# A change to a kernel

A Trainium2 kernel in raw Bass for eight cores. Each change is traced through the code before it is run; then its result is given, and at the end why.

## The inputs

From the reference program:

~~~python
kernel_name = 'mk_seq_preln_d1_jaxref_2048_50e964'
def setup_inputs(seed: int = 0):
    np.random.seed(seed)
    _w = jnp.asarray
    def _L0_attn_setup():
        import jax, jax.numpy as jnp
        import numpy as np
        EPS = 1e-06
        def rms_norm(x, weight):
            xf = x.astype(jnp.float32)
            normed = xf * jax.lax.rsqrt(jnp.mean(xf * xf, axis=-1, keepdims=True) + EPS)
            return normed.astype(x.dtype) * weight
        B, S, E = (2, 4096, 2048)
        H, D, M = (16, 128, 1024)
        key = jax.random.key(seed)
        ks = jax.random.split(key, 8)
        std = 0.02
        return {'query_input': jax.random.normal(ks[0], (B, S, E), dtype=jnp.float32), 'W_in': jax.random.normal(ks[1], (H * D, E), dtype=jnp.float32) * std, 'W_q': jax.random.normal(ks[2], (D, D), dtype=jnp.float32) * std, 'W_k': jax.random.normal(ks[3], (D, D), dtype=jnp.float32) * std, 'W_v': jax.random.normal(ks[4], (D, D), dtype=jnp.float32) * std, 'stored_patterns': jax.random.normal(ks[5], (H, M, D), dtype=jnp.float32) * std, 'norm_query_w': jnp.ones((E,), dtype=jnp.float32), 'norm_retrieved_w': jnp.ones((H * D,), dtype=jnp.float32), 'beta': jnp.asarray(1.0, dtype=jnp.float32)}
    _L0_attn_in = _L0_attn_setup()
    def _L0_ffn_setup():
        import jax, jax.numpy as jnp
        import numpy as np
        HIDDEN = 2048
        INTER = 8192
        B, S = (4, 1024)
        def _qmatmul(x, w_int8, scale):
            y = jnp.einsum('bsh,ho->bso', x, w_int8.astype(x.dtype))
            return y * scale
        key = jax.random.key(seed)
        ks = jax.random.split(key, 7)
        x = jax.random.normal(ks[0], (B, S, HIDDEN), dtype=jnp.float32)
        w_gate = jax.random.randint(ks[1], (HIDDEN, INTER), -128, 128, dtype=jnp.int32).astype(jnp.int8)
        w_up = jax.random.randint(ks[2], (HIDDEN, INTER), -128, 128, dtype=jnp.int32).astype(jnp.int8)
        w_down = jax.random.randint(ks[3], (INTER, HIDDEN), -128, 128, dtype=jnp.int32).astype(jnp.int8)
        s_gate = jax.random.uniform(ks[4], (INTER,), dtype=jnp.float32) * 0.02 + 0.001
        s_up = jax.random.uniform(ks[5], (INTER,), dtype=jnp.float32) * 0.02 + 0.001
        s_down = jax.random.uniform(ks[6], (HIDDEN,), dtype=jnp.float32) * 0.02 + 0.001
        return {'x': x, 'w_gate': w_gate, 'w_up': w_up, 'w_down': w_down, 's_gate': s_gate, 's_up': s_up, 's_down': s_down}
    _L0_ffn_in = _L0_ffn_setup()
    _d = {
        "L0_attn_query_input": _L0_attn_in["query_input"],
        "L0_attn_W_in": _L0_attn_in["W_in"],
        "L0_attn_W_q": _L0_attn_in["W_q"],
        "L0_attn_W_k": _L0_attn_in["W_k"],
        "L0_attn_W_v": _L0_attn_in["W_v"],
        "L0_attn_stored_patterns": _L0_attn_in["stored_patterns"],
        "L0_attn_norm_query_w": _L0_attn_in["norm_query_w"],
        "L0_attn_norm_retrieved_w": _L0_attn_in["norm_retrieved_w"],
        "L0_attn_beta": _L0_attn_in["beta"],
        "L0_ffn_w_gate": _L0_ffn_in["w_gate"],
        "L0_ffn_w_up": _L0_ffn_in["w_up"],
        "L0_ffn_w_down": _L0_ffn_in["w_down"],
        "L0_ffn_s_gate": _L0_ffn_in["s_gate"],
        "L0_ffn_s_up": _L0_ffn_in["s_up"],
        "L0_ffn_s_down": _L0_ffn_in["s_down"],
    }
    _x0 = _d["L0_attn_query_input"]
    _d["L0_attn_query_input"] = jax.random.normal(jax.random.fold_in(jax.random.key(seed), 1), (2, 4096, 2048), dtype=_x0.dtype)
    del _x0
    return _d
~~~

## The kernel

This version passes the check below. Parts that the changes do not touch are left out, as marked.

~~~python
import numpy as np
from contextlib import ExitStack
import concourse.bass as bass
import concourse.mybir as mybir
from concourse.bass_utils import run_bass_kernel_spmd
F32 = mybir.dt.float32
BF16 = mybir.dt.bfloat16
I8 = mybir.dt.int8
I32 = mybir.dt.int32
U8 = mybir.dt.uint8
AF = mybir.ActivationFunctionType
ALU = mybir.AluOpType
NCORE = 8
T = 1024
NT = 8
HT = 512
E = 2048
EC = 16
H = 16
D = 128
M = 1024
MC = 8
II = 8192
IC = 64
NQ = 4
EPS_LN = 1e-5
EPS_RMS = 1e-6
# ... lines 28 to 32 left out
O_A = 84480
O_NS = 117248
O_PAT = 125440
O_FUSE = 0
O_SG = 131072
O_NQT = 133632
O_X = 166400
O_T3 = 182784
O_WR = 184832
O_W = 193024
ARENA = 209408
N_HALF = 14
class Lane:
    def __init__(self, sem):
        self.sem = sem
# ... lines 48 to 50 left out
    def wait(self, *toks):
        for tok in toks:
            if tok is None:
                continue
            sem, val = tok
            if self.seen.get(id(sem), 0) >= val:
                continue
            self.seen[id(sem)] = val
            self.ops.append(lambda En, s=sem, v=val: En.wait_ge(s, v))
    def do(self, fn, *toks):
        self.wait(*toks)
        self.ops.append(fn)
    def tick(self, fn, *toks):
        self.wait(*toks)
        self.n += 1
        self.ops.append(lambda En, fn=fn, s=self.sem: fn(En).then_inc(s, 1))
        return (self.sem, self.n)
class Slot:
    def __init__(self, sem):
        self.sem = sem
        self.n = 0
    def dma(self, lane, dst, src, *toks):
        lane.wait(*toks)
        self.n += 16
        lane.ops.append(lambda En, d=dst, s=src, h=self.sem: En.dma_start(out=d, in_=s).then_inc(h, 16))
        return (self.sem, self.n)
def _build_nc():
    nc = bass.Bass("TRN2", target_bir_lowering=False)
    def din(name, shape, dt):
        return nc.dram_tensor(name, shape, dt, kind="ExternalInput").ap()
    x_d = din("x", [NT, 128, E], F32)
    win_d = din("winT", [H, 128, E], F32)
    mats_d = din("mats", [128, 512], F32)
    cols_d = din("cols", [128, 1 + EC + 2 * IC], F32)
    patT_d = din("patT", [H, 128, M], F32)
    wr_d = din("wr", [128, E], F32)
    sd_d = din("sd", [128, E], F32)
    wg_d = din("wg", [IC, 128, E], I8)
    wu_d = din("wu", [IC, 128, E], I8)
    wd_d = din("wd", [NQ, 16, 128, E], I8)
    out_d = nc.dram_tensor("out", [NT, 128, E], F32, kind="ExternalOutput").ap()
    x1sp_d = nc.dram_tensor("x1sp", [NT, 128, E], F32, kind="ExternalOutput").ap()
    ctx = ExitStack()
    with ctx:
        def sb(name, cols, dt):
            return ctx.enter_context(nc.sbuf_tensor(name, [128, cols], dt))
        AR = sb("arena", ARENA, U8)
        ARb = AR.bitcast(BF16)
        ARf = AR.bitcast(F32)
        mats = sb("mats_s", 512, BF16)
        wk, wq, wvT, ident = [mats[:, i * 128:(i + 1) * 128] for i in range(4)]
        gm = wk
        flag = sb("flag_s", 1, I32)
        cols = sb("cols_s", 1 + EC + 2 * IC, F32)
        beta = cols[:, 0:1]
        nqw = cols[:, 1:1 + EC]
        sgc = cols[:, 1 + EC:1 + EC + IC]
        suc = cols[:, 1 + EC + IC:1 + EC + 2 * IC]
        bsig = sb("bsig_s", 1, F32)
        warm = sb("warm_s", 2, F32)
        rs = sb("rs_s", NT * H, F32)
        bns = sb("bns_s", 2 * 24, F32)
        mv1 = sb("mv1_s", NT * 2, F32)
# ... lines 114 to 119 stand in the diff
        ssq = sb("ssq_s", 3 * NT, F32)
        rq = sb("rq_s", NT, F32)
        mv2 = sb("mv2_s", NT * 2, F32)
        r2 = sb("r2_s", NT, F32)
        n2 = sb("n2_s", NT, F32)
        nwa = sb("nwa_s", 8, F32)
        nwb = sb("nwb_s", 8, F32)
        npa = sb("npa_s", 8, F32)
        npb = sb("npb_s", 8, F32)
        def bv(off, n):
            return ARb[:, off // 2: off // 2 + n]
        def fv(off, n):
            return ARf[:, off // 4: off // 4 + n]
        PS = ctx.enter_context(nc.psum_tensor("PS", [128, 4096], F32))
        PSb = PS.bitcast(BF16)
        def sem(name):
            return ctx.enter_context(nc.semaphore(name))
        pe = Lane(sem("pe"))
        act = Lane(sem("act"))
        dve = Lane(sem("dve"))
        pool = Lane(sem("pool"))
# ... lines 141 to 158 stand in the diff
        def layer(safe):
            bank_free = [[] for _ in range(8)]
            xb = [fv(O_X, 2048), fv(O_X + 8192, 2048), fv(O_A + 16384, 2048), fv(O_A + 24576, 2048)]
# ... lines 162 to 168 stand in the diff
            pj = [bv(O_PJ + i * 1024, 512) for i in range(2)]
            A = bv(O_A, NT * E)
            A3 = A.rearrange("p (j c) -> p j c", c=E)
            nqT = [bv(O_NQT + hf * 16384, 8192).rearrange("p (ec t) -> p ec t", t=HT) for hf in range(2)]
            x1T = nqT
            t3 = fv(O_T3, 512)
            aw = [fv(O_T3, 256), fv(O_T3 + 1024, 256)]
            wr = fv(O_WR, 2048)
# ... lines 177 to 187 stand in the diff
            t_ones = dve.tick(lambda En: En.memset(v3[:, :, D:VW], 1.0))
            slots = [(0, h) for h in range(H)]
            slots += [(1, h) for h in [H - 1] + list(range(8, H - 1)) + list(range(8))]
            NS = len(slots)
            w_heads = []
            w_index = []
            for hf, h in slots:
                if not w_heads or w_heads[-1] != h:
                    w_heads.append(h)
                w_index.append(len(w_heads) - 1)
            e_heads = []
            for hf, h in slots:
                if h not in e_heads:
                    e_heads.append(h)
            t_w = {}
            w_done = {}
            t_pat = {}
            pat_done = {}
            def load_w(n):
                if n < len(w_heads) and n not in t_w:
# ... lines 208 to 214 stand in the diff
                t_wr[1] = s_sc.dma(sp, cols[:, 1 + EC:], cols_d[:, 1 + EC:])
            def newton(dst, src, n, tok, eng):
                def op(f, e=eng):
                    def run():
                        tok[0] = e.tick(f, tok[0])
                    return run
                ops = [op(lambda En: En.tensor_scalar(dst.bitcast(I32), src.bitcast(I32), -0.5, 1597463007.0,
                                                      ALU.mult, ALU.add), dve)]
                if eng is dve:
                    ya, yb = nwa[:, 0:n], nwb[:, 0:n]
                    for _ in range(3):
                        ops += [op(lambda En: En.tensor_tensor(ya, dst, dst, ALU.mult)),
                                op(lambda En: En.scalar_tensor_tensor(yb, ya, -0.5, src, ALU.mult, ALU.mult)),
                                op(lambda En: En.scalar_tensor_tensor(dst, yb, 1.5, dst, ALU.add, ALU.mult))]
                else:
                    ya, yb = npa[:, 0:n], npb[:, 0:n]
                    for _ in range(3):
                        ops += [op(lambda En: En.tensor_tensor(ya, dst, dst, ALU.mult)),
                                op(lambda En: En.tensor_tensor(yb, ya, src, ALU.mult)),
                                op(lambda En: En.tensor_scalar(ya, yb, -0.5, 1.5, ALU.mult, ALU.add)),
                                op(lambda En: En.tensor_tensor(dst, ya, dst, ALU.mult))]
# ... lines 236 to 239 left out
            def moments(xt, k, mv, i0, i1, *toks):
                st = bns[:, k * 24:(k + 1) * 24]
                dve.wait(*toks)
                for i in range(i0, i1):
                    t = dve.tick(lambda En, i=i: En.bn_stats(st[:, i * 6:(i + 1) * 6],
                                                             xt[:, i * 512:(i + 1) * 512]))
                if i1 == 4:
                    t = dve.tick(lambda En: En.bn_aggr(mv, st), t)
                return t
            t_c1 = [None] * NT
# ... lines 250 to 260 stand in the diff
            def ln_shift(j, t):
                return dve.tick(lambda En: En.tensor_scalar(c1[:, 4 * j:4 * j + 1], mv1[:, 2 * j:2 * j + 1],
                                                            r1[:, 2 * j + 1:2 * j + 2], -1.0, ALU.mult, ALU.mult), t)
            t_ic2 = [None, None]
            c13 = c1[:].rearrange("p (j c) -> p j c", c=4)
            mv13 = mv1[:].rearrange("p (j c) -> p j c", c=2)
            r13 = r1[:].rearrange("p (j c) -> p j c", c=2)
            def ln_more(j, n):
                i = slice(j, j + n)
                dve.do(lambda En: En.scalar_tensor_tensor(c13[:, i, 1], mv13[:, i, 0], -1.0, r13[:, i, 0],
                                                          ALU.mult, ALU.mult), (dve.sem, dve.n))
                t = dve.tick(lambda En: En.tensor_scalar(c13[:, i, 2], r13[:, i, 0], 1.0, None, ALU.add))
                t = dve.tick(lambda En: En.reciprocal(ic2[:, i], c13[:, i, 2]), t)
                t_ic2[j // 4] = dve.tick(lambda En: En.scalar_tensor_tensor(e2[:, i], ic2[:, i], EPS_LN, ic2[:, i],
                                                                            ALU.mult, ALU.mult), t)
            t_half = {}
            def ln_apply(j, t_nb, parts=1):
                r, c = r1[:, 2 * j:2 * j + 2], c1[:, 4 * j:4 * j + 4]
                w = E // parts
                for i in range(parts):
                    cs = slice(i * w, (i + 1) * w)
                    t_nqs[j] = pool.tick(lambda En, cs=cs: En.tensor_scalar(ns[j % 2][:, cs], xb[j % 4][:, cs], r[:, 1:2],
                                                                            c[:, 0:1], ALU.mult, ALU.add),
                                         t_nb, t_x[j], nsfree[j % 2])
                    t_half[(j, i * w)] = t_nqs[j]
            def transposed(b, src, k0, n, *toks):
                pb = PSb[:, b * 1024: b * 1024 + n * 128]
                pe.wait(*bank_free[b], *toks)
                for i in range(n):
                    f = lambda En, i=i: En.transpose(pb[:, i * 128:(i + 1) * 128],
                                                     src[:, (k0 + i) * 128:(k0 + i + 1) * 128], ident)
                    if i < n - 1:
                        pe.do(f)
# ... lines 294 to 296 left out
            def nqT_part(j, k0, n, b, eng=dve, between=None):
                pb, t = transposed(b, ns[j % 2], k0, n, t_half.get((j, k0 * 128), t_nqs[j]), t_mats)
                if k0 + n == EC:
                    nsfree[j % 2] = t
                hf, o = j // 4, (j % 4) * 128
                if eng is dve:
                    w3 = nqw[:, k0:k0 + n].unsqueeze(2).to_broadcast([128, n, 128])
                    t = dve.tick(lambda En: En.tensor_tensor(nqT[hf][:, k0:k0 + n, o:o + 128], pb, w3, ALU.mult),
                                 t, t_cols)
                else:
                    act.wait(t)
                    for i in range(n):
                        if between is not None and i == n // 2:
                            between()
                        t = act.tick(lambda En, i=i: En.activation(nqT[hf][:, k0 + i, o:o + 128], pb[:, i, :], AF.Identity,
                                                                   scale=nqw[:, k0 + i:k0 + i + 1]))
                bank_free[b] = [t]
# ... lines 314 to 365 stand in the diff
                act.do(lambda En: En.activation(warm[:, 1:2], warm[:, 0:1], AF.Exp), t_warm[0])
                proj_tiles(0, 2)
                nqT_part(3, 0, 8, 2)
                nqT_part(3, 8, 8, 3)
                proj_tiles(2, 3)
# ... lines 371 to 384 stand in the diff
                    ln_apply(j, ln_shift(j, tk[j][0]))
                for j in range(4, NT):
                    b = 2 + 3 * (j - 4)
                    at(b - 2, 0, lambda j=j: load_late(j))
                    at(b, 3, lambda j=j: stats(j, 0, 2))
                    at(b + 1, 0, lambda j=j: stats(j, 2, 4))
                    at(b + 1, 1, lambda j=j: root(j))
                    at(b + 2, 0, lambda j=j: apply(j))
                    at(b + 2, 2, lambda j=j: nqT_part(j, 0, 8, 6))
                    at(b + 3, 2, lambda j=j: nqT_part(j, 8, 8, 6))
                late = [jobs[k] for k in sorted(jobs)]
                late = [f for fs in late for f in fs]
                sums = []
                for j, s, p in ((0, 9, 0), (1, 9, 3), (2, 12, 0), (3, 12, 3)):
                    sums.append(lambda j=j: squares(j, 0, 0, 8, t_A[0]))
                    at(s, p, sums[-1])
                for j, s, p in ((0, 15, 0), (1, 15, 3), (2, 16, 0), (3, 16, 3)):
                    sums.append(lambda j=j: squares(j, 1, 8, 14, t_A[0]))
                    at(s, p, sums[-1])
                return jobs, late, sums
            t_kT = {}
            tg = [None]
# ... lines 407 to 413 stand in the diff
                                                     start=True, stop=True))
                    dst = kT[:, h * M + c * 512: h * M + (c + 1) * 512]
                    src = bank(b)
                else:
                    for i in range(4):
                        mc = (c - 2) * 4 + i
                        f = lambda En, i=i, mc=mc: En.matmul(bank(b, 128, i * 128), pat[:, mc * 128:(mc + 1) * 128],
                                                             wvT, start=True, stop=True)
                        if i < 3:
                            pe.do(f)
                        else:
                            t = pe.tick(f)
                    g = h * MC + (c - 2) * 4
                    dst = v3[:, g:g + 4, 0:D]
# ... lines 428 to 434 stand in the diff
                    t = dve.tick(lambda En: En.tensor_copy(dst, src), t)
                bank_free[b] = [t]
                (t_kT if c < 2 else t_v).setdefault(h, []).append(t)
            t_pj = {}
            def proj(s, k0, k1):
                hf, h = slots[s]
                n = w_index[s]
                if k0 == 0:
                    pe.wait(t_w[n], *bank_free[6])
                w = wb[n % 4]
                for ec in range(k0, k1):
                    if ec % 8 == 0:
                        pe.wait(*t_nqT[hf][ec])
                    f = lambda En, ec=ec: En.matmul(bank(6), w[:, ec * 128:(ec + 1) * 128], nqT[hf][:, ec, :],
                                                    start=(ec == 0), stop=(ec == EC - 1))
                    if ec < EC - 1:
                        pe.do(f)
                if k1 == EC:
                    projected(s, pe.tick(f))
            def projected(s, t):
# ... lines 455 to 458 left out
                t_pj[s] = dve.tick(lambda En: En.tensor_copy(pj[s % 2], bank(6)), t)
                bank_free[6] = [t_pj[s]]
            def proj_tiles(j0, j1):
                pe.wait(t_w[0])
                for ec in range(EC):
                    if ec % 8 == 0:
                        pe.wait(*t_nqT[0][ec][j0:j1])
                    f = lambda En, ec=ec: En.matmul(bank(6, (j1 - j0) * 128, j0 * 128), wb[0][:, ec * 128:(ec + 1) * 128],
                                                    nqT[0][:, ec, j0 * 128:j1 * 128], start=(ec == 0), stop=(ec == EC - 1))
                    if ec < EC - 1 or j1 < 4:
                        pe.do(f)
# ... lines 470 to 472 left out
            def scores(s, p):
                hf, h = slots[s]
                b = 2 * (p % 2)
                pe.wait(t_pj[s], t_kT[h][p // 2], *bank_free[b], *bank_free[b + 1])
                for i in range(2):
                    mc = 2 * p + i
                    f = lambda En, i=i, mc=mc: En.matmul(bank(b + i), kT[:, h * M + mc * 128: h * M + (mc + 1) * 128],
                                                         pj[s % 2], start=True, stop=True)
                    if i == 0:
                        pe.do(f)
                    else:
                        t = pe.tick(f)
                t = act.tick(lambda En: En.activation(eT[s % 2][:, p * 1024:(p + 1) * 1024], bank(b, 1024), AF.Exp), t)
# ... lines 486 to 488 left out
            def scores_max(s, p):
# ... lines 490 to 492 left out
                pe.wait(t_pj[s], *t_kT[h], *bank_free[0], *bank_free[1])
# ... lines 494 to 497 left out
                t = dve.tick(lambda En: En.tensor_reduce(warm[:, 0:1], bank(0, 1024), mybir.AxisListType.X, ALU.max),
                             t, (act.sem, act.n))
                t = dve.tick(lambda En: En.tensor_scalar(warm[:, 1:2], warm[:, 0:1], -1.0, None, ALU.mult), t)
                t = act.tick(lambda En: En.activation(scratch, bank(0, 1024), AF.Exp, bias=warm[:, 1:2]),
                             t, (pe.sem, pe.n))
# ... lines 503 to 509 left out
            def values(s, j):
# ... lines 511 to 513 left out
                if j % 2 == 0:
                    pe.wait(*bank_free[b])
# ... lines 516 to 534 left out
            t_spill = [None] * NT
# ... lines 536 to 554 left out
            def rows_g(hf, banks, eng):
                j0 = hf * 4
                js = [j0 + i for i in range(4)]
# ... lines 558 to 564 left out
                def mean():
                    cs = (0, 1, 2) if hf == 0 else (0, 1)
# ... lines 567 to 580 left out
                def weighted(j, c):
                    cs = slice(c * 256, (c + 1) * 256)
                    tok[("w", c % 2)] = pool.tick(lambda En: En.tensor_tensor(aw[c % 2], A3[:, j, cs], wr[:, cs], ALU.mult),
                                                  t_A[hf], t_wr[0], tok.get(("s", c % 2)))
                def summed_w(j, c):
                    x = xg[j % 3]
                    cs = slice(c * 256, (c + 1) * 256)
                    tok[("s", c % 2)] = dve.tick(lambda En: En.scalar_tensor_tensor(
                        x[:, cs], aw[c % 2], rq[:, j:j + 1], x[:, cs], ALU.mult, ALU.add),
                        t_x[j], t_rq[0], tok[("w", c % 2)])
                    if c % 2 == 1:
                        ended(j, c // 2, tok[("s", 1)])
                def summed(j, c):
                    x = xg[j % 3]
                    cs = slice(c * 512, (c + 1) * 512)
                    t = dve.tick(lambda En: En.scalar_tensor_tensor(
                        t3, A3[:, j, cs], rq[:, j:j + 1], wr[:, cs], ALU.mult, ALU.mult), t_rq[0], t_wr[0], tok.get("t3"))
                    tok["t3"] = dve.tick(lambda En: En.tensor_tensor(x[:, cs], x[:, cs], t3, ALU.add), t_x[j], t)
                    ended(j, c, tok["t3"])
                def ended(j, c, t):
                    tok[(j, c)] = t
                    if c == 3:
                        t_spill[j] = s_spill[j].dma(sp, x1sp_d[j], xg[j % 3], t)
                def stats(j, c):
                    x, st, mv = xg[j % 3], bns[:, (j % 2) * 24:(j % 2) * 24 + 24], mv2[:, 2 * j:2 * j + 2]
                    u = u1[:, 2 * j:2 * j + 1]
                    t = dve.tick(lambda En: En.bn_stats(st[:, c * 6:(c + 1) * 6], x[:, c * 512:(c + 1) * 512]), tok[(j, c)])
                    if c == 3:
                        t = dve.tick(lambda En: En.bn_aggr(mv, st), t)
                        tok[j] = [dve.tick(lambda En: En.tensor_scalar(u, mv[:, 1:2], e2[:, j:j + 1], None, ALU.add), t)]
                def root(j, n):
                    u = u1[:, 2 * j:2 * j + 2 * n].rearrange("p (j c) -> p j c", c=2)[:, :, 0]
                    tok[j][0] = tok[j + n - 1][0]
                    run_all(newton(r2[:, j:j + n], u, n, tok[j], eng))
                    mv = mv2[:, 2 * j:2 * j + 2 * n].rearrange("p (j c) -> p j c", c=2)[:, :, 0]
                    def shift():
                        t = dve.tick(lambda En: En.scalar_tensor_tensor(n2[:, j:j + n], mv, -1.0, r2[:, j:j + n],
                                                                        ALU.mult, ALU.mult), tok[j][0])
                        for i in range(n):
                            tok[j + i] = [t]
                    return shift
                def x1n(j):
                    t_x1n[j] = act.tick(lambda En: En.activation(ns[j % 2], xg[j % 3], AF.Identity,
                                                                 bias=n2[:, j:j + 1], scale=r2[:, j:j + 1]),
                                        tok[j][0], nsfree[j % 2])
                    if j + 3 < NT:
                        load_x(j + 3, t_spill[j], t_x1n[j])
                def x1T_of(j, pos):
                    for k, k0 in enumerate((0, 8)):
# ... lines 630 to 636 stand in the diff
                        for c in range(4):
                            at(p0 + 2 * c + 2, lambda j=j, c=c: stats(j, c))
                        at(p0 + 9, lambda j=j: shifts.update({j: root(j, 1)}))
                        at(p0 + 11, lambda j=j: shifts[j]())
                        at(p1, lambda j=j: x1n(j))
                        x1T_of(j, (p1 + 2, p1 + 4))
                    for j, p0 in ((4, 35), (5, 36), (6, 47), (7, 48)):
                        at(p0, lambda j=j: squares(j, 1, 8, 16, t_A[1]))
                else:
                    for i, j in enumerate(js):
                        p0 = 6 + 6 * i
                        for c in range(4):
                            at(p0 + (0, 0, 2, 2)[c], lambda j=j, c=c: summed(j, c))
                            at(p0 + (3, 3, 4, 4)[c], lambda j=j, c=c: stats(j, c))
                        at(p0 + 5, lambda j=j: root(j, 1)())
                        at(p0 + 8, lambda j=j: x1n(j))
                        x1T_of(j, (p0 + 10, p0 + 12))
                return sorted(plan, key=lambda e: e[0])
            def slow_attention(late, sums):
                for s in range(NS):
# ... lines 657 to 661 left out
                    if hf == 0 and s > 0:
                        for c in range(4):
                            kv(e_heads.index(h), c, dve)
# ... lines 665 to 670 left out
                for j in range(3):
                    load_x(j, t_nqs[NT - 1], pat_done[H - 1])
# ... lines 673 to 676 left out
            def load_late(j):
                t_x[j] = s_x[j % 4].dma(sp, xb[j % 4], x_d[j], t_nqs[j - 4], t_w[max(t_w)])
            jobs, late, sums = second_rows()
# ... lines 680 to 708 left out
            fuse = bv(O_FUSE, IC * T).rearrange("p (ic t) -> p ic t", t=T)
# ... lines 710 to 717 left out
            def load_gu(i):
                if i >= NI:
                    return
                ic = items[i][0]
# ... lines 722 to 730 left out
            def item(i, late=None):
                ic, hfs = items[i]
# ... lines 733 to 740 left out
                for k, (b0, w) in enumerate(((bg, wg), (bu, wu))):
                    pe.wait(t_wg[i][k])
                    for n, hf in enumerate(hfs):
                        pe.wait(*bank_free[b0 + n], *t_x1T[hf])
                        for hc in range(EC):
                            f = lambda En, n=n, hf=hf, hc=hc, b0=b0, w=w: En.matmul(
                                bank(b0 + n), w[:, hc * 128:(hc + 1) * 128], x1T[hf][:, hc, :],
# ... lines 748 to 750 left out
                            else:
                                pe.do(f)
                    if k == 0:
                        t_g = t
# ... lines 755 to 762 left out
                t_s = act.tick(lambda En: En.activation(sg, bank(bg, 512 * nh), AF.Silu, scale=sgc[:, ic:ic + 1]),
                               t_g, t_wr[1], sg_free[z], pv_done[0])
                c0 = hfs[0] * 512
                t = dve.tick(lambda En: En.scalar_tensor_tensor(fuse[:, ic, c0:c0 + 512 * nh], bank(bu, 512 * nh),
                                                                suc[:, ic:ic + 1], sg, ALU.mult, ALU.mult), t_u, t_s, t_wr[1])
                sg_free[z] = t
                for n in range(nh):
                    bank_free[bg + n] = [t_s]
                    bank_free[bu + n] = [t]
                t_fuse[ic] = t
            pv_done = [None]
            def tail_values():
                for j in range(4):
                    values(NS - 1, j)
                pv_done[0] = (pe.sem, pe.n)
            okb = bv(O_ET + 8192, 128)
            cnt = bv(O_ET + 8448, 1)
# ... lines 780 to 786 stand in the diff
                            tf[0], *bank_free[7])
                tf[0] = dve.tick(lambda En: En.tensor_copy(cnt, bank(7, 1)), t)
                bank_free[7] = [tf[0]]
            def check_all():
                t = pe.tick(lambda En: En.matmul(PS[0:1, 7 * 512:7 * 512 + 1], cnt, v3[:, 0, D:D + 1],
                                                 start=True, stop=True), tf[0], *bank_free[7])
                t_flag[0] = dve.tick(lambda En: En.tensor_scalar(flag[0:1, :], PS[0:1, 7 * 512:7 * 512 + 1],
                                                                 float(NT * H * 128), None, ALU.not_equal), t)
                bank_free[7] = [t_flag[0]]
            checks = {N_HALF + 1: check_rows, N_HALF + 2: check_heads, N_HALF + 3: check_all}
            for i in range(NI):
                if i == 0 and not safe:
                    item(0, tail_values)
                else:
                    if i == N_HALF:
                        assert not side
                        t_gend = (dve.sem, dve.n)
                        act.wait(t_gend, t_spill[5], t_x1n[5])
                    item(i)
                    while side and side[0][0] <= 3 * i:
                        side.pop(0)[1]()
                    if not safe and i in checks:
# ... lines 809 to 816 stand in the diff
            NG = NQ * 16
            t_wd = {}
            wd_done = {}
            def load_wd(g):
                if g < NG and g not in t_wd:
                    toks = [wd_done.get(g - 8)]
                    if g < 8:
                        toks += g_end if g < 3 else [h_end]
                    t_wd[g] = s_wd[g % 8].dma(pool, wdb[g % 8], wd_d[g // 16, g % 16], *toks)
            for g in range(8):
                load_wd(g)
            fb = [bg for bg in range(8)]
            jorder = fb[4:] + fb[:4] if (NI - 1) % 2 == 0 else fb[:4] + fb[4:]
            t_xr = {}
            ep = {}
            t_out = {}
            pairs = [(q, j) for q in range(NQ) for j in jorder]
# ... lines 834 to 862 stand in the diff
                                            wdb[(q * 16 + g) % 8][:, c * 512:(c + 1) * 512],
                                            start=(ic == 0), stop=(ic == IC - 1))
            for q in range(NQ):
                for g in range(14):
                    pe.wait(t_wd[q * 16 + g], *[t_fuse[g * 4 + c] for c in range(4)])
                    for j in jorder:
                        if g == 0:
                            pe.wait(*bank_free[j])
                        for c in range(4):
                            if j == jorder[-1] and c == 3:
                                wd_done[q * 16 + g] = pe.tick(down(q, g, j, c))
                            else:
                                pe.do(down(q, g, j, c))
                    load_wd(q * 16 + g + 8)
                pe.wait(t_wd[q * 16 + 14], t_wd[q * 16 + 15], *t_fuse[56:])
                for k, j in enumerate(jorder):
                    for g in (14, 15):
                        for c in range(4):
                            if g == 15 and c == 3:
# ... lines 882 to 895 stand in the diff
            e.wait(t_flag[0])
        fast = [e.ops for e in lanes]
        for e in lanes:
            e.ops = []
            e.wait(*ends)
        outs_slow = layer(True)
# ... lines 902 to 929 left out
def _prepare(L0_attn_query_input, L0_attn_W_in, L0_attn_W_q, L0_attn_W_k, L0_attn_W_v,
# ... lines 931 to 936 left out
    B, S, E_ = x.shape
    xt = x.reshape(B * S, E_)
    winT = np.ascontiguousarray(f32(L0_attn_W_in).reshape(H, 128, EC, 128).transpose(0, 3, 2, 1)).reshape(H, 128, E)
# ... lines 940 to 942 left out
    cols = np.ascontiguousarray(np.concatenate(
        [np.broadcast_to(f32(L0_attn_beta).reshape(1, 1), (128, 1)), f32(L0_attn_norm_query_w).reshape(EC, 128).T,
         f32(L0_ffn_s_gate).reshape(IC, 128).T, f32(L0_ffn_s_up).reshape(IC, 128).T], axis=1))
# ... lines 946 to 957 left out
        in_maps.append(dict(shared, x=xs))
    return in_maps, (B, S, E_)
def kernel(**inputs):
    in_maps, (B, S, E_) = _prepare(**inputs)
# ... lines 962 to 965 left out
~~~

## The check

Each version is built for the chip and then run in the instruction-level simulator with its race detector on. The run must end, and the outputs must be finite and agree with the reference within bounds. A version can fail by a data race, a semaphore race, a deadlock, NaN or inf, wrong values, a read of memory that it has not written, or a refusal by the build. The simulator fills memory that was never written with NaN and refuses most reads of bytes that still belong to an earlier tile.

## Change 1, to the kernel above

~~~diff
--- before.py
+++ after.py
@@ -114,6 +114,7 @@
         u1 = sb("u1_s", NT * 2, F32)
         r1 = sb("r1_s", NT * 2, F32)
         c1 = sb("c1_s", NT * 4, F32)
+        epc = sb("epc_s", 2, F32)
         ic2 = sb("ic2_s", NT, F32)
         e2 = sb("e2_s", NT, F32)
         ssm = sb("ssm_s", NT, F32)
@@ -141,18 +142,17 @@
         sp = Lane(sem("sp"))
         s_cols = Slot(sem("dcols"))
         s_mats = Slot(sem("dmats"))
-        s_xh = Slot(sem("dxh"))
         s_sc = Slot(sem("dsc"))
         s_x = [Slot(sem("dx%d" % i)) for i in range(4)]
         s_w = [Slot(sem("dw%d" % i)) for i in range(4)]
-        s_pat = [Slot(sem("dp%d" % i)) for i in range(2)]
+        s_pat = [Slot(sem("dp%d" % i)) for i in range(4)]
         s_wr = Slot(sem("dwr"))
         s_spill = [Slot(sem("dsp%d" % i)) for i in range(NT)]
         s_wd = [Slot(sem("dwd%d" % i)) for i in range(8)]
         s_sd = Slot(sem("dsd"))
         s_xg = [Slot(sem("dxg%d" % i)) for i in range(3)]
-        s_xr = [Slot(sem("dxr%d" % i)) for i in range(4)]
-        s_out = [Slot(sem("dout%d" % i)) for i in range(4)]
+        s_xr = [Slot(sem("dxr%d" % i)) for i in range(8)]
+        s_out = [Slot(sem("dout%d" % i)) for i in range(9)]
         def bank(b, n=512, at=0):
             return PS[:, b * 512 + at: b * 512 + at + n]
         t_flag = [None]
@@ -162,7 +162,7 @@
             xg = [fv(O_X, 2048), fv(O_X + 8192, 2048), fv(O_PAT, 2048)]
             ns = [bv(O_NS, 2048), bv(O_NS + 4096, 2048)]
             wb = [bv(O_W + i * 4096, 2048) for i in range(4)]
-            patb = [bv(O_PAT + i * 2048, 1024) for i in range(2)]
+            patb = [bv(O_PAT + i * 2048, 1024) for i in range(4)]
             kT = bv(O_KT, 16384)
             v3 = bv(O_V, H * MC * VW).rearrange("p (g c) -> p g c", c=VW)
             eT = [bv(O_ET + i * 8192, 4096) for i in range(2)]
@@ -177,11 +177,11 @@
             t_x = [None] * NT
             t_cols = s_cols.dma(act, cols[:, 0:1 + EC], cols_d[:, 0:1 + EC])
             t_mats = s_mats.dma(pool, mats[:], mats_d)
-            t_xh = s_xh.dma(sp, xb[0][:, 0:1024], x_d[0][:, 0:1024])
-            t_x[0] = s_x[0].dma(sp, xb[0][:, 1024:E], x_d[0][:, 1024:E])
-            for j in range(1, 4):
+            for j in range(4):
                 t_x[j] = s_x[j].dma(sp, xb[j], x_d[j])
             t_warm = [dve.tick(lambda En: En.memset(warm[:], 1.0))]
+            dve.do(lambda En: En.memset(epc[:, 0:1], EPS_LN))
+            t_epc = dve.tick(lambda En: En.memset(epc[:, 1:2], EPS_RMS * EPS_LN))
             t_warm[0] = act.tick(lambda En: En.activation(warm[:, 1:2], warm[:, 0:1], AF.Sigmoid), t_warm[0])
             t_bsig = act.tick(lambda En: En.activation(bsig[:], beta, AF.Sigmoid), t_cols)
             t_warm[0] = act.tick(lambda En: En.sqrt(warm[:, 1:2], warm[:, 0:1]), t_warm[0])
@@ -208,7 +208,7 @@
                     t_w[n] = s_w[n % 4].dma(pool, wb[n % 4], win_d[w_heads[n]], w_done.get(n - 4))
             def load_pat(n):
                 if n < H and n not in t_pat:
-                    t_pat[n] = s_pat[n % 2].dma(pool, patb[n % 2], patT_d[e_heads[n]], pat_done.get(n - 2))
+                    t_pat[n] = s_pat[n % 4].dma(pool, patb[n % 4], patT_d[e_heads[n]], pat_done.get(n - 4))
             t_wr = [None, None]
             def load_wr():
                 t_wr[0] = s_wr.dma(sp, wr, wr_d, t_w[max(t_w)])
@@ -250,11 +250,10 @@
             t_nqs = [None] * NT
             nsfree = [None, None]
             t_nqT = [{0: [], 8: []}, {0: [], 8: []}]
-            def ln_in(j, i0=0, i1=4, loaded=None):
+            def ln_in(j, i0=0, i1=4):
+                return moments(xb[j % 4], j % 2, mv1[:, 2 * j:2 * j + 2], i0, i1, t_x[j])
+            def radicands(j, t):
                 u, mv = u1[:, 2 * j:2 * j + 2], mv1[:, 2 * j:2 * j + 2]
-                t = moments(xb[j % 4], j % 2, mv, i0, i1, loaded or t_x[j])
-                if i1 < 4:
-                    return None
                 dve.do(lambda En: En.tensor_scalar(u[:, 0:1], mv[:, 1:2], EPS_LN, None, ALU.add), t)
                 return dve.tick(lambda En: En.tensor_scalar(u[:, 1:2], mv[:, 1:2], 1.0 + EPS_RMS,
                                                             EPS_RMS * EPS_LN, ALU.mult, ALU.add), t)
@@ -314,52 +313,58 @@
                 t_nqT[hf][k0].append(t)
             def first_rows():
                 t_s = [None] * 4
+                def root(j):
+                    t_s[j] = act.tick(lambda En: En.activation(r1[:, 2 * j + 1:2 * j + 2], mv1[:, 2 * j + 1:2 * j + 2],
+                                                               AF.Sqrt, bias=epc[:, 1:2], scale=1.0 + EPS_RMS),
+                                      t_s[j], t_epc)
                 def inverse(j):
-                    u = u1[:, 2 * j:2 * j + 2]
-                    t_s[j] = dve.tick(lambda En: En.reciprocal(u, u), (dve.sem, dve.n))
-                def root(j):
-                    t_s[j] = act.tick(lambda En: En.sqrt(r1[:, 2 * j:2 * j + 2], u1[:, 2 * j:2 * j + 2]), t_s[j])
+                    r = r1[:, 2 * j + 1:2 * j + 2]
+                    t_s[j] = dve.tick(lambda En: En.reciprocal(r, r), t_s[j])
+                def roots(n):
+                    return act.tick(lambda En: En.activation(r13[:, 0:n, 0], mv13[:, 0:n, 1], AF.Sqrt, bias=epc[:, 0:1]),
+                                    (dve.sem, dve.n))
                 def apply(j):
                     ln_apply(j, ln_shift(j, t_s[j]), 2)
                 def turn(n):
                     pe.wait(t_mats)
                     for _ in range(n):
                         pe.do(lambda En: En.matmul(bank(6, 384), ident, mats[:, 128:512], start=True, stop=True))
-                ln_in(0, 0, 2, t_xh)
-                ln_in(0, 2, 4)
+                def last_roots():
+                    root(3)
+                    t_r0[0] = roots(4)
+                t_s[0] = ln_in(0)
+                root(0)
                 inverse(0)
-                root(0)
                 apply(0)
                 pool.wait(t_x[2])
                 load_pat(0)
                 load_w(0)
-                nqT_part(0, 0, 8, 0, act)
+                t_s[1] = ln_in(1)
+                nqT_part(0, 0, 8, 0, act, lambda: root(1))
+                nqT_part(0, 8, 8, 1, act)
                 t_g = pe.tick(lambda En: En.matmul(bank(7, 128), wk, wq, start=True, stop=True), t_mats)
-                ln_in(1)
+                tg[0] = act.tick(lambda En: En.activation(gm, bank(7, 128), AF.Identity, scale=bsig[:, 0:1]),
+                                 t_g, t_bsig)
+                bank_free[7] = [tg[0]]
+                ln_in(2, 0, 1)
                 inverse(1)
-                root(1)
-                nqT_part(0, 8, 8, 1, act)
-                ln_in(2, 0, 1)
                 apply(1)
-                ln_in(2, 1, 4)
+                t_s[2] = ln_in(2, 1, 4)
+                nqT_part(1, 0, 8, 2, act, lambda: root(2))
+                ln_in(3, 0, 1)
                 inverse(2)
-                nqT_part(1, 0, 8, 2, act, lambda: root(2))
-                nqT_part(1, 8, 8, 3, act)
-                turn(6)
-                ln_in(3, 0, 1)
                 apply(2)
                 load_pat(1)
                 load_w(1)
-                ln_in(3, 1, 4)
+                t_s[3] = ln_in(3, 1, 4)
+                nqT_part(1, 8, 8, 3, act, last_roots)
+                turn(6)
                 inverse(3)
-                root(3)
                 apply(3)
+                load_pat(2)
                 load_w(2)
-                nqT_part(2, 0, 8, 0, act)
-                tg[0] = dve.tick(lambda En: En.tensor_scalar(gm, bank(7, 128), bsig[:, 0:1], None, ALU.mult),
-                                 t_g, t_bsig)
-                bank_free[7] = [tg[0]]
-                nqT_part(2, 8, 8, 1)
+                nqT_part(2, 0, 8, 0)
+                nqT_part(2, 8, 8, 1, act)
                 turn(2)
                 kv(0, 0, act, 4)
                 kv(0, 1, act, 5)
@@ -371,14 +376,21 @@
                 proj_tiles(3, 4)
                 kv(0, 2, dve, 7)
                 kv(0, 3, act, 4)
+                load_pat(3)
                 load_w(3)
+            t_r0 = [None]
+            def first_more():
+                t = dve.tick(lambda En: En.reciprocal(r13[:, 0:4, 0], r13[:, 0:4, 0]), t_r0[0])
+                ln_more(0, 4)
             def second_rows():
-                jobs = {(1, 0): [lambda: ln_more(0, 4)], (14, 0): [lambda: ln_more(4, 4)], (11, 0): [load_wr]}
+                jobs = {(1, 0): [first_more], (14, 0): [lambda: ln_more(4, 4)], (11, 0): [load_wr]}
                 def at(s, p, f):
                     jobs.setdefault((s, p), []).append(f)
                 tk = {}
                 def stats(j, i0, i1):
-                    tk[j] = [ln_in(j, i0, i1)]
+                    t = ln_in(j, i0, i1)
+                    if i1 == 4:
+                        tk[j] = [radicands(j, t)]
                 def root(j):
                     run_all(newton(r1[:, 2 * j:2 * j + 2], u1[:, 2 * j:2 * j + 2], 2, tk[j], pool))
                 def apply(j):
@@ -407,7 +419,7 @@
             t_v = {}
             def kv(n, c, eng, b=7):
                 h = e_heads[n]
-                pat = patb[n % 2]
+                pat = patb[n % 4]
                 pe.wait(t_pat[n], tg[0], *bank_free[b])
                 if c < 2:
                     t = pe.tick(lambda En: En.matmul(bank(b), gm, pat[:, c * 512:(c + 1) * 512],
@@ -428,7 +440,7 @@
                     src = bank(b).rearrange("p (g d) -> p g d", d=D)
                 if c == 3:
                     pat_done[n] = t
-                    load_pat(n + 2)
+                    load_pat(n + 4)
                 if eng is act:
                     t = act.tick(lambda En: En.activation(dst, src, AF.Copy), t)
                 else:
@@ -630,7 +642,7 @@
                         at(pos[k], lambda k0=k0: x1T_part(hf, j, k0, banks[(k0 // 8) % len(banks)]))
                 shifts = {}
                 if hf == 0:
-                    for j, p0, p1 in zip(js, (6, 17, 28, 39), (19, 28, 40, 51)):
+                    for j, p0, p1 in zip(js, (6, 17, 28, 39), (20, 28, 40, 51)):
                         for c in range(8):
                             at(p0 - 1 + c, lambda j=j, c=c: weighted(j, c))
                             at(p0 + c, lambda j=j, c=c: summed_w(j, c))
@@ -780,7 +792,7 @@
             tf = [None]
             def check_rows():
                 ok = fv(O_ET + 8704, 128)
-                t = dve.tick(lambda En: En.tensor_scalar(ok, rs[:], 2.0 ** -60, None, ALU.is_ge), pv_done[0])
+                t = dve.tick(lambda En: En.tensor_scalar(ok, rs[:], 2.0 ** 60, None, ALU.is_ge), pv_done[0])
                 tf[0] = dve.tick(lambda En: En.scalar_tensor_tensor(okb, rs[:], 2.0 ** 60, ok, ALU.is_le, ALU.mult), t)
             def check_heads():
                 t = pe.tick(lambda En: En.matmul(bank(7, 1), okb, v3[:, 0, D:D + 1], start=True, stop=True),
@@ -809,8 +821,8 @@
                         checks[i]()
             sdt = fv(O_WR, 2048)
             wdb = [bv(O_X + i * 4096, 2048) for i in range(3)] + [bv(O_NQT + i * 4096, 2048) for i in range(5)]
-            xr = [fv(O_NQT + 20480 + i * 2048, 512) for i in range(4)]
-            ob = [fv(O_X + 12288, 512), fv(O_X + 14336, 512), fv(O_NQT + 28672, 512), fv(O_NQT + 30720, 512)]
+            xr = [fv(O_W + i * 2048, 512) for i in range(8)]
+            ob = [fv(O_X + 12288, 512), fv(O_X + 14336, 512)] + [fv(O_NQT + 20480 + i * 2048, 512) for i in range(6)]
             h_end = up_done[NI - 1]
             g_end = t_x1n[5:] + t_spill[5:]
             t_sd = s_sd.dma(sp, sdt, sd_d, t_gend)
@@ -834,29 +846,32 @@
             def load_xr(k):
                 if k < len(pairs):
                     q, j = pairs[k]
-                    t_xr[k] = s_xr[k % 4].dma(act, xr[k % 4], x1sp_d[j][:, q * 512:(q + 1) * 512],
-                                              t_spill[j], ep.get(k - 4), h_end)
-            for k in range(4):
+                    t_xr[k] = s_xr[k % 8].dma(act, xr[k % 8], x1sp_d[j][:, q * 512:(q + 1) * 512],
+                                              t_spill[j], ep.get(k - 8), h_end)
+            for k in range(8):
                 load_xr(k)
             t_res = {}
             def residual(k):
                 if k < len(pairs) and k not in t_res:
                     j = pairs[k][1]
-                    t_res[k] = act.tick(lambda En: En.activation(xr[k % 4], xr[k % 4], AF.Identity,
+                    t_res[k] = act.tick(lambda En: En.activation(xr[k % 8], xr[k % 8], AF.Identity,
                                                                  bias=c1[:, 4 * j + 1:4 * j + 2],
                                                                  scale=c1[:, 4 * j + 2:4 * j + 3]), t_xr[k])
                 return t_res.get(k)
-            def epilogue(k, t):
+            def epilogue(k, t, a, b, out):
                 q, j = pairs[k]
-                o = ob[k % 4]
-                t = dve.tick(lambda En: En.tensor_tensor(o, bank(j), sdt[:, q * 512:(q + 1) * 512], ALU.mult),
-                             t, t_sd, t_out.get(k - 4), h_end, *g_end)
+                o = ob[k % 8][:, a:b]
+                cs = slice(q * 512 + a, q * 512 + b)
+                t = dve.tick(lambda En: En.tensor_tensor(o, bank(j, b - a, a), sdt[:, cs], ALU.mult),
+                             t, t_sd, t_out.get(k - 8), h_end, *g_end)
                 bank_free[j] = [t]
-                t = dve.tick(lambda En: En.tensor_tensor(o, o, xr[k % 4], ALU.add), t, residual(k))
+                t = dve.tick(lambda En: En.tensor_tensor(o, o, xr[k % 8][:, a:b], ALU.add), t, residual(k))
                 ep[k] = t
-                t_out[k] = s_out[k % 4].dma(sp, out_d[j][:, q * 512:(q + 1) * 512], o, t)
+                t = out.dma(sp, out_d[j][:, cs], o, t)
                 residual(k + 1)
-                load_xr(k + 4)
+                load_xr(k + 8)
+                return t
+            ends_out = []
             def down(q, g, j, c):
                 ic = g * 4 + c
                 return lambda En: En.matmul(bank(j), fuse[:, ic, j * 128:(j + 1) * 128],
@@ -882,14 +897,17 @@
                                 t = pe.tick(down(q, g, j, c))
                             else:
                                 pe.do(down(q, g, j, c))
-                    epilogue(q * 8 + k, t)
+                    n = q * 8 + k
+                    for a, b, out in ((0, 256, s_out[7]), (256, 512, s_out[8])) if n == 31 else ((0, 512, s_out[n % 8]),):
+                        t_out[n] = epilogue(n, t, a, b, out)
+                        ends_out.append(t_out[n])
                 wd_done[q * 16 + 14] = t
                 wd_done[q * 16 + 15] = t
                 load_wd(q * 16 + 22)
                 load_wd(q * 16 + 23)
-            return [t_out[k] for k in range(len(pairs) - 4, len(pairs))]
+            return ends_out[-9:]
         outs_fast = layer(False)
-        slots_all = [s_cols, s_sc, s_mats, s_wr, s_sd, s_xh] + s_x + s_w + s_pat + s_spill + s_wd + s_xg + s_xr + s_out
+        slots_all = [s_cols, s_sc, s_mats, s_wr, s_sd] + s_x + s_w + s_pat + s_spill + s_wd + s_xg + s_xr + s_out
         ends = [(e.sem, e.n) for e in (pe, act, dve, pool, sp) if e.n] + [(e.sem, e.n) for e in slots_all]
         lanes = (pe, act, dve, pool, sp)
         for e in lanes:
~~~

### Trace

1. Hunks in order.
- New `epc` [128,2].
- `s_xh` removed; `s_pat` 2→4, `s_xr` 4→8, `s_out` 4→9 semaphores.
- `patb` 2→4 buffers at O_PAT.
- `xb[0]` loaded by one DMA; two DVE memsets of `epc`, token `t_epc`.
- `load_pat` and `kv` index mod 4; `load_pat(n + 4)`.
- `ln_in` split; `radicands` added.
- `first_rows` reordered: ACT Sqrt with bias `epc`, then DVE reciprocal; `gm` written by ACT from bank 7; `load_pat(2)`, `load_pat(3)`.
- `first_more`, `t_r0`; `stats` calls `radicands`.
- `x1n` position 19→20 for j=0.
- `check_rows` lower bound 2^-60→2^60.
- `xr` eight buffers at O_W, `ob` eight buffers; mod 8; last epilogue split in two; `ends_out[-9:]`.

2. `epc`. The first memset is `dve.do` without an increment, the second gives `t_epc`. `root` waits on `t_epc`. The DVE queue is strict FIFO per the Trainium skill's "PSUM — Partial Sum Buffer", and `roots` further waits `(dve.sem, dve.n)`, a tick many instructions later. Both columns are ordered before their readers.

3. Statistics. `root(j)` computes sqrt(var·(1+EPS_RMS)+EPS_RMS·EPS_LN) into `r1[:, 2j+1]`, and `inverse` takes the reciprocal: the same quantity as the former sqrt(1/u). `t_s[j]` chains bn_aggr → ACT → DVE → `ln_shift`. `roots(4)` is issued after `ln_in(3, 1, 4)`, so all four `mv13[:, :, 1]` exist. `first_more` waits `t_r0[0]`; `ln_more` starts with a wait on `(dve.sem, dve.n)`, which is the reciprocal's tick. Does `bns` get overwritten early? `ln_in(2, 0, 1)` rewrites half 0 after DVE has waited on root(0), which waited on bn_aggr(0). `ln_in(3, 0, 1)` rewrites half 1 after `inverse(1)` likewise. `u1[0:8]` is no longer written in `first_rows`; in `rows_g`, `stats` writes `u1[:, 2j]` before `root` reads it.

4. `gm` on ACT. `tg[0]` waits `t_g`, the only PE read of `wk`, and `t_bsig`. `turn` reads `mats[:, 128:512]`, disjoint from `gm`. `kv` waits `tg[0]`, and `bank_free[7] = [tg[0]]`. The two `eng is act` transposes of tile 0 use banks 0 and 1, not 7. `nqT_part(2, 0, 8, 0)` on DVE waits through `bank_free[0]` and carries `t_cols`. ACT covers `t_cols` through `t_bsig`. Nothing is open here.

5. `patb`. Four buffers of 2048 bytes span 125440..133632. `xg[2]` already spans the same 8192 bytes, and O_NQT starts at 133632, so no overlap with `nqT`. O_SG = 131072 lies inside `patb[2]` (129536..131584) and `patb[3]`. `sg` is first written in `item`, by ACT after `t_g`, a PE tick that follows all `kv` matmuls; matmuls complete in program order according to "PSUM — Partial Sum Buffer", and each `kv` waited for its DMA. Loads: n=0..3 in `first_rows`, n=4 after `pat_done[0]`, n=15 after `pat_done[11]` into slot 3. Each semaphore has one DMA in flight. `load_x(j, ..., pat_done[H - 1])` covers `xg[2]`.

6. `xr` at O_W: 8×2048 = 16384, 193024+16384 = 209408 = ARENA, an exact fit. The loads wait `h_end`, the last up-projection tick. The placement of the gate and up weight buffers is in lines left out; any PE reader of them precedes `h_end`. `ob[2..7]` span O_NQT+20480..+32768, above `wdb[3..7]` which end at +20480. k=8 reloads slot 0 after `ep[0]`; k=31 after `ep[23]`; k=32 is skipped.

7. Split epilogue, n=31. First half goes on `s_out[7]`, after `t_out[23]`; second on `s_out[8]`. Both read bank j on DVE only, and `residual(31)` is cached, so it is applied once. `ends_out` has 33 entries; the last nine are n=24..30 and both halves. Closed.

8. Position 20 for `x1n(0)`: shift at 17, `x1T_of` at 22 and 24, and `x1n(1)` at 28 follows. The next `x1n` into `ns[0]` is that of j=2, at 40. The order holds.

9. `check_rows`. `ok = rs >= 2^60`, `okb = (rs <= 2^60)·ok`. The product is 1 only where `rs` equals 2^60 exactly. With weights of standard deviation 0.02 the softmax sums sit near 1024, or their reciprocal. So `okb` is 0, `cnt` is 0, the total is 0, and `not_equal` against 8·16·128 = 16384 sets `flag` to 1. In the passing version the flag is 0 on these inputs. The branch on `flag` is in lines left out; the printed code builds `outs_slow = layer(True)` for it. The change therefore forces the fallback pass to run after the fast one. The question becomes whether `layer(True)` is correct on the printed lines.

10. Start of the fallback. Every lane waits `*ends`, which holds the final count of every lane and of every slot in `slots_all`, including the new `s_out[8]`. All fast-path work is complete. Inputs are reloaded: `mats` (so `wk` is restored before `gm` is rebuilt), `cols`, `xb`, `patb`, and `v3` ones are set again. `t_r0` and the dictionaries are local to `layer`. Lane `seen` values persist and remain valid, as the fast ops have run.

11. `scores_max`. It reduces bank 0..1 into `warm[:, 0:1]`, waiting `t` and `(act.sem, act.n)`; the negation waits `t`; the Exp waits `t` and `(pe.sem, pe.n)`. The bias is per partition, so partitions must be tokens here; lines 494 to 497 that decide this are left out. These waits on whole-lane counts serialize the three engines around `warm` and banks 0 and 1.

12. `first_more` in the fallback. `late` is built from the jobs in sorted order, before the `squares` jobs are added, so `first_more` at key (1,0) is included. It reads `t_r0[0]` at call time; `roots(4)` was recorded in `first_rows`. If `first_rows` were skipped the wait would be `None`, but the call sites are left out.

13. Fallback FFN. With `safe`, `item(0)` has no `tail_values`, `pv_done[0]` stays `None` and is skipped by `wait`; `checks` are not run. In `rows_g` the `hf == 0` plan includes `squares` for j=4..7 on `t_A[1]`, whose production is unprinted. `slow_attention` calls `kv(e_heads.index(h), c, dve)` in slot order 1..15, so the mod-4 pattern loads chain as in step 5. The down projection is the same code as steps 6 and 7, with slot counts continuing from the fast pass.

14. Weighing. No printed line of the reordering, the buffers or the split epilogue leaves a race, an unwritten read or an illegal operand. The one certain effect is the flag at 1, which is a switch to exercise the fallback; the fallback recomputes the full result with a max-subtracted softmax and overwrites `out`. The riskiest new accesses are the fallback's first DMAs into `xb`, `mats` and `patb` over fast-path data, closed by `e.wait(*ends)`. The remaining risk is a fault in the unprinted slow attention, which the passing check never executed: a race first, wrong values or an unwritten read next. The forecast is a pass with moderate confidence.

Verdict before the run: it passes the check (chance of passing: 62 in 100).

### Result

The version passed the check.

## Why change 1 passed

A near version failed with a data race:

~~~text
PsumBankConflict: PSUM bank conflict (core 0): DVE READ(PS) and the earlier PE WRITE(PS) both use PSUM bank 7, partitions 0-31, and nothing orders them: the earlier instruction is PE instruction #8403 and engine DVE is only synchronized with PE instructions through #8395.
Prior Instruction I-9157 :  PE Matmult out=[dt.float32@PS_set+3840:[[4096, 128], [1, 256]]] in=[dt.bfloat16@arena_set+76800:[[104704, 128], [1, 256]], dt.bfloat16@arena_set+65408:[[104704, 128], [1, 128]]] start_tensor_calc=False stop_tensor_calc=True tile_size=(128, 128) tile_position=(0, 0)  update:S[pe]++1
[cut]
~~~

From that version to this one (the hunks that bear on the fault; one other is left out):

~~~diff
--- before.py
+++ after.py
@@ -868,14 +868,14 @@
                 t = dve.tick(lambda En: En.tensor_tensor(o, o, xr[k % 8][:, a:b], ALU.add), t, residual(k))
                 ep[k] = t
-                t = (out or s_out[k % 8]).dma(sp, out_d[j][:, cs], o, t)
+                t = out.dma(sp, out_d[j][:, cs], o, t)
                 residual(k + 1)
                 load_xr(k + 8)
                 return t
             ends_out = []
-            def down(q, g, j, c, a=0, b=512):
+            def down(q, g, j, c):
                 ic = g * 4 + c
-                return lambda En: En.matmul(bank(j, b - a, a), fuse[:, ic, j * 128:(j + 1) * 128],
-                                            wdb[(q * 16 + g) % 8][:, c * 512 + a:c * 512 + b],
-                                            start=(ic == 0), stop=(ic == IC - 1 and b == 512))
+                return lambda En: En.matmul(bank(j), fuse[:, ic, j * 128:(j + 1) * 128],
+                                            wdb[(q * 16 + g) % 8][:, c * 512:(c + 1) * 512],
+                                            start=(ic == 0), stop=(ic == IC - 1))
             for q in range(NQ):
                 for g in range(14):
@@ -892,14 +892,14 @@
                 pe.wait(t_wd[q * 16 + 14], t_wd[q * 16 + 15], *t_fuse[56:])
                 for k, j in enumerate(jorder):
-                    halves = ((0, 256, s_out[7]), (256, 512, s_out[8])) if q * 8 + k == 31 else ((0, 512, None),)
-                    for a, b, out in halves:
-                        for g in (14, 15):
-                            for c in range(4):
-                                if g == 15 and c == 3:
-                                    t = pe.tick(down(q, g, j, c, a, b))
-                                else:
-                                    pe.do(down(q, g, j, c, a, b))
-                        t_out[q * 8 + k] = epilogue(q * 8 + k, t, a, b, out)
-                        ends_out.append(t_out[q * 8 + k])
+                    for g in (14, 15):
+                        for c in range(4):
+                            if g == 15 and c == 3:
+                                t = pe.tick(down(q, g, j, c))
+                            else:
+                                pe.do(down(q, g, j, c))
+                    n = q * 8 + k
+                    for a, b, out in ((0, 256, s_out[7]), (256, 512, s_out[8])) if n == 31 else ((0, 512, s_out[n % 8]),):
+                        t_out[n] = epilogue(n, t, a, b, out)
+                        ends_out.append(t_out[n])
                 wd_done[q * 16 + 14] = t
                 wd_done[q * 16 + 15] = t
~~~

The exposed place is the split of the last epilogue, n=31. In the near version the split reached into the matmuls: for each half, eight `down(q, g, j, c, a, b)` matmuls were issued, then `epilogue` ran. DVE's read of `bank(j, b - a, a)` for columns 0..256 waited only on that half's tick, while PE went on writing columns 256..512 of the same bank. The message fits: `PS_set+3840` is 7×512+256, 256 wide, `stop_tensor_calc=True`, and #8403 − #8395 = 8, the second half's two groups of four. The DVE reader is not printed, but it is synchronized with PE through #8395, the first half's last matmul, and that is the tick on which the first-half multiply waits.

The rule comes from the message and from the Trainium skill's "PSUM — Partial Sum Buffer", which agree that two engines on one bank and quadrant must be ordered; the page adds that they collide even at disjoint columns, so the guard goes by bank.

In this version `down` writes the whole `bank(j)`, and `t = pe.tick(down(q, g, j, c))` at `g == 15 and c == 3` is the bank's last write. Both calls `epilogue(n, t, a, b, out)` receive that same outer `t`, and that page states matmuls complete in program order. Only the DVE work and the two output DMAs are split. No chip run is shown.

The trace in hindsight. Step 7 touched the deciding place, noting that both halves read bank j on DVE only, but it did not name the closing fact: both calls wait on the same final matmul tick. Step 14 ranked the fallback's first DMAs as riskiest instead. Steps 5, 6, 9, 11, 12 and 13 rested on left-out lines (`sg` placement, gate and up buffers, the `flag` branch, slow attention). The pass settles the doubt about the fallback for the simulator only, provided the branch was taken; no run output shows that.

To carry over. When an evacuation of a PSUM bank is split into column ranges, check that every part waits on the last matmul into that bank, not only on the last matmul into its own columns, unless PE is ordered after that part's read before it writes the bank again.
